# A change to a kernel

A Trainium2 kernel in raw Bass. Each change is traced through the code before it is run; then its result is given, and at the end why.

## The inputs

The reference program's inputs, by name, type and shape:

~~~text
x: float32 [1250, 1024]
src: int32 [20000]
dst: int32 [20000]
edge_type_8: int32 [20000]
L0_gnn_weight: float32 [8, 1024, 1024]
L0_gnn_root: float32 [1024, 1024]
L0_gnn_bias: float32 [1024]
L0_gnn_w_gate: float32 [2048, 1024]
L0_gnn_b_gate: float32 [1024]
L1_gnn_W: float32 [1024, 1024]
L1_gnn_b: float32 [1024]
~~~

## The kernel

This version passes the check below. Parts that the changes do not touch are left out, as marked.

~~~python
import concourse.bass as bass
from concourse import mybir
from contextlib import ExitStack
F32 = mybir.dt.float32
F32R = mybir.dt.float32r
F16 = mybir.dt.float16
BF16 = mybir.dt.bfloat16
I32 = mybir.dt.int32
I16 = mybir.dt.int16
ALU = mybir.AluOpType
ACT = mybir.ActivationFunctionType
AXIS_X = mybir.AxisListType.X
P = 128
N, D, R, E = 1250, 1024, 8, 20000
NT = (N + P - 1) // P
NPAD = NT * P
LAST = N - (NT - 1) * P
KT = D // P
HW = 512
EPART, ECOL = 125, E // 125
EROWS = ECOL // 2
NPAIR = (E // 2 + N // 2 + NT * (P - 1)) // P
ETILES = 2 * NPAIR
NKEY = NT * R
# ... lines 25 to 27 left out
UNITS_Y = 2 * R
TILES_BODY = 2 * NT
SUBSTEPS = 2 * TILES_BODY
YROWS = R * NPAD
NCOL = NPAD // 2
# ... lines 33 to 40 left out
PLACE_TILE = 19
PLACE_TILES = 5
# ... lines 43 to 49 left out
TURN0_STEP, TURN1_STEP = 412, 416
SUMS0_STEP, SUMS1_STEP = 219, 321
LEAD = 2
STEPS_GEMM = SUBSTEPS * (UNITS_Y + 4) // 2
STEPS_ALL = STEPS_GEMM + 2 * NT
def spread(start, end):
    steps = end - start
# ... lines 57 to 65 left out
        self.eng, self.sem, self.at = eng, sem, 0
    def link(self, ins):
        ins.then_inc(self.sem, 1)
        self.at = self.at + 1
        self.eng.wait_ge(self.sem, self.at)
# ... lines 71 to 77 stand in the diff
    hhi_d = dram("h_hi", (KT * P, D))
    hlo_d = dram("h_lo", (KT * P, D))
    rec_d = dram("records", (P * ETILES, 4), I32)
    edge_d = dram("edge_rows", (2, E), F16)
    ctx = ExitStack()
    with ctx:
# ... lines 84 to 86 left out
        for name, size in (("xt_hi", KT * NPAD * 4), ("xt_lo", KT * NPAD * 4), ("w_hi", 32 * KB), ("w_lo", 32 * KB),
# ... lines 88 to 91 left out
        def place(name, shape, dt, where, skip=0):
            return nc.alloc_sbuf_tensor_at(name, shape, dt, offset=at[where] + skip)
# ... lines 94 to 101 left out
        XHI = place("XHI", [P, KT * NPAD], F32R, "xt_hi")
        XLO = place("XLO", [P, KT * NPAD], F32R, "xt_lo")
        WHI = place("WHI", [P, 2 * KT * HW], F32R, "w_hi")
        WLO = place("WLO", [P, 2 * KT * HW], F32R, "w_lo")
        WORK = place("WORK", [P, 7 * D], F32, "work")
        SPHI = place("SPHI", [P, 2 * D], F32R, "split_hi")
        SPLO = place("SPLO", [P, 2 * D], F32R, "split_lo")
        STAGE = place("STAGE", [P, 2, HW], F32, "stage")
        ONEHOT = place("ONEHOT", [P, SLOTS, P], F32R, "onehot")
        xhi = XHI[:, :].rearrange("p (k n) -> p k n", k=KT)
        xlo = XLO[:, :].rearrange("p (k n) -> p k n", k=KT)
        rows_hi, rows_lo = (place(name, [P, KT * NPAD], F32, at_name)[:, :].rearrange("p (k n) -> p k n", k=KT)
                            for name, at_name in (("ROWS_HI", "xt_hi"), ("ROWS_LO", "xt_lo")))
        GCN = 2 * KT * HW
        gcn_hi = XHI[:, 0:GCN].rearrange("p (k n) -> p k n", k=KT)
        gcn_lo = XLO[:, 0:GCN].rearrange("p (k n) -> p k n", k=KT)
# ... lines 118 to 124 stand in the diff
        whi = WHI[:, :].rearrange("p (b k n) -> p b k n", b=2, k=KT)
        wlo = WLO[:, :].rearrange("p (b k n) -> p b k n", b=2, k=KT)
        hhi = WHI[:, :].rearrange("p (s n) -> p s n", s=KT)
# ... lines 128 to 130 left out
        HST_HI = place("HST_HI", [P, D], F32R, "stage")
        HST_LO = place("HST_LO", [P, D], F32R, "xt_hi", (UT + D) * 4)
        CIN = [place("CIN0", [P, NPAD], I16, "raw_w"), place("CIN1", [P, NPAD], I16, "stage")]
        U = WORK[:, 0:NT * HW].rearrange("p (g n) -> p g n", g=NT)
        COUNT = WORK[:, 0:NT * NPAD // 2].bitcast(I16).rearrange("p (g n) -> p g n", g=NT)
# ... lines 136 to 138 left out
        XIN = WORK[:, 5 * D:7 * D].rearrange("p (r n) -> p r n", r=2)
        ROOT = WORK[:, 6 * D:7 * D]
        USUM = place("USUM", [P, D], F32, "raw_w")[:, :]
# ... lines 142 to 145 left out
        GATE = [place("GATE", [P, D], F32, "split_hi", 4 * D)[:, :], WORK[:, 0:D]]
# ... lines 147 to 151 left out
        KEYHOT = place("KEYHOT", [P, 2, CHUNK, NKEY], F16, "split_hi")
# ... lines 153 to 156 left out
        DSTHOT = place("DSTHOT", [P, 4, NCOL], BF16, "split_hi")
        SRCHOT = place("SRCHOT", [P, 4, P], BF16, "split_hi", 4 * NCOL * 2)
        TALLY = place("TALLY", [P, 2, NCOL], I32, "split_lo")
        WORTH = place("WORTH", [P, ETILES], F32, "raw_w")
# ... lines 161 to 210 left out
        IDENT = small("IDENT", [P, P], F32)
        GROUP = small("GROUP", [1, NPAIR], I32)
        DINV = small("DINV", [P, NT], F32)
        SRC_LOC = place("SRC_LOC", [P, ETILES], F32, "early")
        CELL = place("CELL", [P, ETILES], F32, "early", 4 * ETILES)
        ADDR = place("ADDR", [EPART, ECOL], I32, "early", 8 * ETILES)
        COLS = place("COLS", [P, NCOL], F16, "early", 8 * ETILES + 4 * ECOL)
# ... lines 218 to 223 left out
        STATS = small("STATS", [P, 2, 6], F32)
# ... lines 225 to 230 left out
        PG = ctx.enter_context(nc.psum_tensor("PG", [P, 4, HW], F32))
        PM = ctx.enter_context(nc.psum_tensor("PM", [P, 4, HW], F32))
        def sem(name):
            return ctx.enter_context(nc.semaphore(name))
# ... lines 235 to 239 left out
        w_hi = sem("w_hi")
        w_split = sem("w_split")
        gemm_done = sem("gemm_done")
        evac_done = sem("evac_done")
        y_out = [sem(f"y_out{b}") for b in range(2)]
# ... lines 245 to 285 left out
        pair_done = sem("pair_done")
        pair_added = sem("pair_added")
        agg_out = sem("agg_out")
        u0_in = [sem(f"u0_in{b}") for b in range(4)]
        u0_summed = sem("u0_summed")
# ... lines 291 to 301 stand in the diff
        u_in = sem("u_in")
        gate_in = [sem(f"gate_in{b}") for b in range(2)]
        rows_in = sem("rows_in")
        gcn_in = [sem(f"gcn_in{c}") for c in range(4)]
# ... lines 306 to 343 left out
                return TANH_SECOND
            return TANH_ODD if t % 2 else TANH_MAIN
# ... lines 346 to 358 stand in the diff
            return 2 if t == 1 else 0
        def h_bank(t):
            return 0 if t == NT - 2 else 2
        def counts_of(d, b):
            if d == 0:
                return SPHI[:, 0:NPAD], SPLO[:, 0:NPAD]
            return XHI[:, b * NPAD:(b + 1) * NPAD], XLO[:, b * NPAD:(b + 1) * NPAD]
        def after(eng, s, value):
            if not (isinstance(value, int) and value <= 0):
                eng.wait_ge(s, value)
        @block.sync
        def _(sp):
            def load_slice(b, k, weight, h):
                sp.dma_start(wraw[:, b, k, :], weight[k * P:(k + 1) * P, h * HW:(h + 1) * HW]).then_inc(w_in[b][k], 16)
            def load_unit(n, b, weight, h):
                for k in range(KT):
                    sp.wait_ge(gemm_done, (n - 1) * NT + max(0, k - 1))
                    load_slice(b, k, weight, h)
            def load_x(t):
                if t >= 2:
                    sp.wait_ge(x_turned, 2 * (t - 1))
                rows = min(P, N - t * P)
                sp.dma_start(XIN[0:rows, t % 2, :], x[t * P:t * P + rows, :]).then_inc(x_in[t % 2], 16)
# ... lines 382 to 393 left out
            for h in range(2):
                for i in range(1 - h, R // 2):
                    for b in range(2):
                        weight = w_rel[bass.ds(2 * i + b, 1), :, :].rearrange("a p n -> (a p) n")
                        load_unit(2 * i + (b + h * R), b, weight, h)
            for n, (weight, h) in enumerate([(w_root, 0), (w_root, 1), (w_gate[D:2 * D], 0), (w_gate[D:2 * D], 1)]):
                load_unit(UNITS_Y + n, n % 2, weight, h)
# ... lines 401 to 407 stand in the diff
                after(sp, u_ready, t)
# ... lines 409 to 454 stand in the diff
                    sp.wait_ge(msg_split, 2 * NPAIR - 1)
                    sp.dma_start(USUM[:, 0:HW], agg_d[0:P, :]).then_inc(sums0_in, 16)
# ... lines 457 to 464 stand in the diff
            load_gate(1)
            load_u(3)
# ... lines 467 to 472 left out
            def load_c(d, b):
                after(sp, c_split, d - 1)
                sp.dma_start(CIN[b][:, :], count_d[:, bass.ds(d * NPAD, NPAD)]).then_inc(c_in[b], 16)
            def load_res(d, b):
                after(sp, out_ready, d - 1)
                sp.dma_start(res[b], x1_d[bass.ds(d * P, P), :]).then_inc(res_in[b], 16)
# ... lines 479 to 484 stand in the diff
                sp.dma_start(hlo[:, s, :].bitcast(F32), hlo_d[s * P:(s + 1) * P, :]).then_inc(h_in[s], 16)
            load_c(1, 1)
# ... lines 487 to 497 left out
        def _(pool):
# ... lines 499 to 553 left out
            pool.wait_ge(cells_added, NPAIR + AHEAD)
# ... lines 555 to 559 left out
            for run in range(2):
                for b in range(2):
                    pool.wait_ge(y_out[b], 16 * R * NT // 2 * (run + 1))
                pool.wait_ge(rows_free, run + 1)
                for tile in range(ETILES):
                    pair = tile // 2 + run * NPAIR
                    after(pool, msg_split if tile % 2 else pair_summed, pair - (SLOTS - 1))
                    pool.sem_inc(passed_pool, 1)
                    pool.indirect_dma_start(
                        out=raw[tile % (2 * SLOTS)], out_offset=None, in_=y_d[0:(run + 1) * YROWS, :],
                        in_offset=bass.IndirectOffsetOnAxis(ap=REC[:, tile, 0:1], axis=0),
                        bounds_check=(run + 1) * YROWS - 1, oob_is_err=False).then_inc(got[tile % (2 * SLOTS)], 16)
                if run == 0:
                    pool.wait_ge(pair_added, NPAIR)
# ... lines 574 to 587 stand in the diff
                nc.gpsimd.tensor_tensor(gcn_lo[:, k, cols], gcn_raw[:, k, cols], gcn_hi[:, k, cols].bitcast(F32),
                                        ALU.subtract).then_inc(gcn_split, 1)
            def rstd(t):
                pool.wait_ge(var_ready, t + 1)
                nc.gpsimd.tensor_tensor(RSTD[:, :], VAR[:, :], MINUS_HALF[:, 0:1], ALU.pow).then_inc(rstd_ready, 1)
            for k in range(KT // 2):
                gcn_low(0, k)
            rstd(0)
            for k in range(KT // 2, KT):
# ... lines 597 to 603 stand in the diff
        @block.tensor
        def _(pe):
            def turn_x(t):
# ... lines 607 to 609 left out
                for half in range(2):
                    g = 2 * t + half
                    bank = g % 4 if t < 4 else g % 2
                    after(pe, x_split, g - 3 if t < 5 else g - 1)
                    for j in range(4):
                        k = 4 * half + j
                        last = pe.transpose(PM[:, bank, j * P:(j + 1) * P], XIN[:, t % 2, k * P:(k + 1) * P], IDENT[:, :])
                    last.then_inc(x_turned, 1)
            def gemm(i, jt, b, first_unit=False):
                j, t = jt // NT, jt % NT
                q = i * TILES_BODY + jt
                bank = jt % 4
# ... lines 622 to 627 left out
                for k in range(4 * b, 4 * b + 4):
                    if first_unit and t == 0:
                        pe.wait_ge(w_split, k + 1)
                    for n, (lhs, rhs) in enumerate(((xhi, whi), (xhi, wlo), (xlo, whi))):
                        last = pe.matmul(PG[:, bank, :], lhs[:, k, t * P:(t + 1) * P], rhs[:, j % 2, k, :],
                                         start=(k == 0 and n == 0), stop=(k == KT - 1 and n == 2))
                if b == 1:
                    last.then_inc(gemm_done, 1)
            def count_pair(pair, n):
# ... lines 637 to 639 left out
                for e in range(2):
                    for h in range(2):
                        last = pe.matmul(PM[:, 2 * (n % 2) + h, 0:NCOL // 2], SRCHOT[:, (2 * n + e) % 4, :],
# ... lines 643 to 652 left out
            def turn_edges():
                pe.wait_ge(edge_cast, 1)
                pe.wait_ge(x_split, 2 * 4)
                for a in range(3):
                    for h in range(2):
                        last = pe.transpose(PM[0:EPART, 2, (2 * a + h) * EROWS:(2 * a + h + 1) * EROWS],
                                            EDGE_F[:, a, h * EPART:(h + 1) * EPART], IDENT[0:EROWS, 0:EROWS])
                last.then_inc(edge_turned, 1)
            def histogram(c):
                pe.wait_ge(chunk_ready, c + 1)
                after(pe, hist_taken, c)
                for e in range(CHUNK):
                    hot = LOCHOT[0:EPART, c % 2, e, :]
                    pe.matmul(PM[:, 2, e * NT:(e + 1) * NT], hot, GRPHOT[0:EPART, c % 2, e, :], start=True, stop=True)
                    last = pe.matmul(PM[:, 3, 0:NKEY], hot, KEYHOT[0:EPART, c % 2, e, :],
                                     start=(c == 0 and e == 0), stop=(c == CHUNKS - 1 and e == CHUNK - 1))
                last.then_inc(chunk_done, 1)
# ... lines 670 to 674 left out
            def look_up(c):
                pe.wait_ge(lanes_ready, c + 1)
                for e in range(CHUNK):
# ... lines 678 to 680 left out
                    for part in range(2):
                        last = pe.matmul(PM[:, 1 + e // 6, e % 6 * NKEY:(e % 6 + 1) * NKEY], hot, COUNT_16[:, part, :],
                                         start=(part == 0), stop=(part == 1))
                last.then_inc(looked_up, 1)
            def sort_matmuls(q):
# ... lines 686 to 691 left out
                c, part = divmod(q - PLACE_TILE, PLACE_TILES)
                if 0 <= c < CHUNKS and part == 1:
                    look_up(c)
            def turn_u0(t):
                pe.wait_ge(u0_summed, t + 1)
# ... lines 697 to 707 stand in the diff
                    pe.wait_ge(u0_split, t + 1)
# ... lines 709 to 720 stand in the diff
                        turn_u0(0)
                    gemm(s // SUBSTEPS, s % SUBSTEPS // 2, s % 2)
                    return
                t, h = divmod(s - STEPS_GEMM, 2)
# ... lines 725 to 727 left out
            def steps(start, end, pairs={}, pair_step=None):
                for s in range(start, end):
                    half_tile(s)
                    for pair in pairs.get(s, ()):
                        pair_step(pair, pair)
# ... lines 733 to 748 left out
            pe.wait_ge(cells_taken, NPAIR + AHEAD)
            pe.transpose(PM[:, 3, 0:P], DEG_MAX[:, 0:1].to_broadcast([P, P]), IDENT[:, :]).then_inc(deg_max_turned, 1)
            steps(RUN0_FROM, RUN1_FROM, RUN0_PAIRS, lambda pair, n: message_pair(pair, n % SLOTS, 0))
            steps(RUN1_FROM, TURN0_STEP, RUN1_PAIRS, lambda pair, n: message_pair(pair, n % SLOTS, 1))
            def turn_u(t):
                pe.wait_ge(u_ready, t + 1)
                after(pe, u_split, t)
                for k in range(KT // 2):
                    last = pe.transpose(PM[:, 0, k * P:(k + 1) * P], USUM[:, HW + k * P:HW + (k + 1) * P], IDENT[:, :])
                last.then_inc(u_turned, 1)
            def gate(t, h):
                bank = z_bank(t) + h
                pe.wait_ge(u_split, t + 1)
                if t < 2:
# ... lines 763 to 769 stand in the diff
                    s = h * (KT // 2) + k
                    if t == 0:
                        pe.wait_ge(w_split, (UNITS_Y + 5) * KT + s + 1)
                    for n, (lhs, rhs) in enumerate(((high, whi), (high, wlo), (low, whi))):
                        last = pe.matmul(PG[:, bank, :], lhs[:, k * P:(k + 1) * P], rhs[:, 1, s, :],
                                         start=(k == 0 and n == 0), stop=(k == KT // 2 - 1 and n == 2))
                if h == 1:
                    last.then_inc(z_done, 1)
            def turn_x1(t):
                pe.wait_ge(x1_ready, t + 1)
                after(pe, x1_split, t)
                for k in range(KT):
                    last = pe.transpose(PM[:, 2 + k // 4, (k % 4) * P:(k % 4 + 1) * P], X1[t % 2][:, k * P:(k + 1) * P], IDENT[:, :])
                last.then_inc(x1_turned, 1)
            def conv_in(t, h):
# ... lines 785 to 793 left out
                for k in range(KT):
                    if t == 0:
                        pe.wait_ge(gcn_split, h * KT + k + 1)
                    for n, (lhs, rhs) in enumerate(((high, gcn_hi), (high, gcn_lo), (low, gcn_hi))):
                        last = pe.matmul(PG[:, h_bank(t) + h, :], lhs[:, k * P:(k + 1) * P], rhs[:, k, h * HW:(h + 1) * HW],
                                         start=(k == 0 and n == 0), stop=(k == KT - 1 and n == 2))
                if h == 1:
                    last.then_inc(h_done, 1)
# ... lines 802 to 839 left out
            def conv(d, b, first):
# ... lines 841 to 844 left out
                for s in order:
# ... lines 846 to 856 left out
                    for n, part in enumerate(h_parts(s)):
                        for h in range(2):
                            last = pe.matmul(PG[:, 2 * b + h, :], c_hi[:, s * P:(s + 1) * P],
# ... lines 860 to 862 left out
            def conv_by_halves(d, b):
# ... lines 864 to 866 left out
                for h in range(2):
                    for s in range(KT + 2):
                        for n, part in enumerate(h_parts(s)):
                            last = pe.matmul(PG[:, 2 * b + h, :], c_hi[:, s * P:(s + 1) * P], part[:, h * HW:(h + 1) * HW],
# ... lines 871 to 886 left out
        def _(act):
            def x_high(t):
                for half in range(2):
                    g = 2 * t + half
                    act.wait_ge(x_turned, g + 1)
                    bank = g % 4 if t < 4 else g % 2
# ... lines 893 to 922 left out
            def scale_row(pair, slot, run):
                act.wait_ge(got[2 * slot], 16 * (run * NPAIR // SLOTS + pair // SLOTS + 1))
                nc.scalar.activation(raw[2 * slot], raw[2 * slot], ACT.Copy,
                                     scale=REC[:, 2 * pair, 1:2].bitcast(F32)).then_inc(row_scaled, 1)
            def msg_high(pair, slot, run):
                act.wait_ge(pair_summed, run * NPAIR + pair + 1)
                after(act, pair_done, run * NPAIR + pair + 1 - SLOTS)
                nc.scalar.activation(sp_hi[:, slot, :], raw[2 * slot + 1], ACT.Copy).then_inc(msg_hi, 1)
            def message(pair, run):
                if pair == 0:
                    scale_row(0, 0, run)
                if pair + 1 < NPAIR:
                    scale_row(pair + 1, (pair + 1) % SLOTS, run)
                msg_high(pair, pair % SLOTS, run)
            def take_counts(pair, n):
                act.wait_ge(cells_done, pair + (1 + AHEAD))
                act.wait_ge(cells_added, pair + (AHEAD - 1))
                nc.scalar.activation(TALLY[:, n % 2, :].rearrange("p (h n) -> p h n", h=2),
# ... lines 941 to 952 stand in the diff
                    evac(i, jt)
                if STEPS_GEMM - 2 <= s < STEPS_ALL - 2:
                    u0_high((s - STEPS_GEMM + 2) // 2)
# ... lines 956 to 967 stand in the diff
                                act.wait_ge(src_fields, 2)
                                src_hot(0)
                                src_hot(1)
                            take_counts(pair, pair)
                            if pair + 2 < NPAIR:
                                src_hot(pair + 2)
                        else:
                            message(pair, run)
# ... lines 976 to 992 left out
            def gcn_high(h):
                cols = slice(h * HW, (h + 1) * HW)
                for k in range(KT):
                    act.wait_ge(gcn_in[2 * h + k // (KT // 2)], 16)
                    nc.scalar.activation(gcn_hi[:, k, cols], gcn_raw[:, k, cols], ACT.Copy).then_inc(gcn_high_done, 1)
            def u_high(t):
# ... lines 999 to 1001 left out
                nc.scalar.activation(u_parts(t)[0], PM[:, 0, :], ACT.Copy).then_inc(u_hi, 1)
# ... lines 1003 to 1007 left out
            def h_high(t, d0, d1):
                act.wait_ge(h_done, t + 1)
                act.wait_ge(dinv_ready, 1)
                for half, d_ap in ((0, d0), (1, d1)):
                    nc.scalar.activation(d_ap, PG[:, h_bank(t) + half, :], ACT.Copy, scale=DINV[:, bass.ds(t, 1)]).then_inc(h_hi, 1)
            def x1_high(t):
# ... lines 1014 to 1020 left out
                for half in range(2):
                    nc.scalar.activation(x1_parts(t)[0][:, half * HW:(half + 1) * HW], PM[:, 2 + half, :], ACT.Copy).then_inc(x1_hi, 1)
                act.dma_start(x1_d[bass.ds(t * P, P), :], X1[t % 2]).then_inc(x1_out[t % 2], 16)
            def h_store(t):
                act.wait_ge(h_split, t + 1)
                act.dma_start(hhi_d[bass.ds(t * P, P), :], HST_HI[:, :].bitcast(F32)).then_inc(h_out, 16)
                act.dma_start(hlo_d[bass.ds(t * P, P), :], HST_LO[:, :].bitcast(F32)).then_inc(h_out, 16)
            def staged_h(t):
                if t == 0:
                    act.wait_ge(mixed, 2)
                after(act, h_out, t * 32)
                h_high(t, HST_HI[:, 0:HW], HST_HI[:, HW:D])
            u_high(0)
# ... lines 1034 to 1047 stand in the diff
            x1_high(0)
            gcn_high(1)
            for i in range(NT - 3):
# ... lines 1051 to 1066 left out
            def store(d, b, rows):
                act.wait_ge(out_ready, d + 1)
                if rows == P:
                    act.dma_start(out[bass.ds(d * P, P), :], result[b]).then_inc(out_done[b], 16)
                else:
                    act.dma_start(out[d * P:N, :], result[b][0:rows, :]).then_inc(out_done[b], 16)
# ... lines 1073 to 1080 left out
        def _(dve):
# ... lines 1082 to 1084 left out
            def x_low(t):
                for half in range(2):
# ... lines 1087 to 1090 left out
                    bank = g % 4 if t < 4 else g % 2
# ... lines 1092 to 1222 left out
            def sort_step(q):
# ... lines 1224 to 1244 left out
                elif q >= PLACE_TILE:
                    c, part = divmod(q - PLACE_TILE, PLACE_TILES)
# ... lines 1247 to 1258 left out
            def count_setup():
# ... lines 1260 to 1277 left out
                for g in range(NT):
                    last = V.tensor_copy(COUNT[:, g, g * P:(g + 1) * P], IDENT[:, :])
                link(last)
            def count_hot(pair, n):
                dve.wait_ge(cells_done, pair + (AHEAD - 1))
                for e in range(2):
                    s = (2 * n + e) % 4
                    tile = bass.ds(pair * 2 + e, 1)
                    last = V.tensor_scalar(DSTHOT[:, s, :], COLS[:, :], CELL[:, tile], WORTH[:, tile], ALU.is_equal, ALU.mult)
# ... lines 1287 to 1289 left out
            def count_add(pair, n):
# ... lines 1291 to 1293 left out
                V.tensor_tensor(acc, acc, TALLY[:, n % 2, :].bitcast(I16), ALU.add).then_inc(cells_added, 1)
                dve.wait_ge(cells_added, pair + 1 + AHEAD)
            def msg_sum(pair, slot, run):
                dve.wait_ge(got[2 * slot + 1], 16 * (run * NPAIR // SLOTS + pair // SLOTS + 1))
                dve.wait_ge(row_scaled, run * NPAIR + pair + 1)
                V.scalar_tensor_tensor(raw[2 * slot + 1], raw[2 * slot + 1], REC[:, 2 * pair + 1, 1:2].bitcast(F32),
                                       raw[2 * slot], ALU.mult, ALU.add).then_inc(pair_summed, 1)
                V.tensor_scalar(ONEHOT[:, slot, :], IOTA[:, 0:P], REC[:, 2 * pair, 2:3].bitcast(F32), None,
                                ALU.is_equal).then_inc(pair_ready, 1)
            def msg_low(pair, slot, run):
                dve.wait_ge(msg_hi, run * NPAIR + pair + 1)
                V.tensor_tensor(sp_lo[:, slot, :], raw[2 * slot + 1], sp_hi[:, slot, :].bitcast(F32),
                                ALU.subtract).then_inc(msg_split, 1)
            def msg_add(pair, n, run):
                g = group_of(pair)
                dve.wait_ge(pair_done, pair + (run * NPAIR + 1))
                acc = U[:, bass.ds(g, 1), :].rearrange("p a n -> p (a n)")
                V.tensor_tensor(acc, acc, PM[:, n % SLOTS, :], ALU.add).then_inc(pair_added, 1)
                dve.wait_ge(pair_added, pair + (run * NPAIR + 1))
            def count_step(pair):
# ... lines 1314 to 1316 left out
                if pair == NPAIR - 1:
# ... lines 1318 to 1322 left out
                msg_low(pair, pair % SLOTS, run)
            def last_adds(run):
                for pair in range(NPAIR - (SLOTS - 1), NPAIR):
# ... lines 1326 to 1353 stand in the diff
                        pair_step(pair)
                    if s % 2 == 0 and s % SUBSTEPS > 0:
                        w_low_next(s // SUBSTEPS, s % SUBSTEPS // 2 - 1)
                    if s >= STEPS_GEMM - 12:
                        upper_gate_work(s)
                    for pair in messages.get(s, ()):
                        message_step(pair, run)
# ... lines 1361 to 1381 left out
            for row in raw[:4]:
                last = V.memset(row, 0.0)
            last.then_inc(rows_free, 1)
# ... lines 1385 to 1394 left out
            V.tensor_scalar(REC[:, :, 0], REC[:, :, 0], float(YROWS), None, ALU.add).then_inc(rows_free, 1)
# ... lines 1396 to 1399 left out
            def make_u(t):
# ... lines 1401 to 1406 left out
                V.tensor_tensor(USUM[:, HW:D], U[:, t, :], ROOT[:, HW:D], ALU.add).then_inc(u_ready, 1)
            def u_low(t):
                high, low = u_parts(t)
                dve.wait_ge(u_hi, t + 1)
                V.tensor_tensor(low, PM[:, 0, :], high.bitcast(F32), ALU.subtract).then_inc(u_split, 1)
            def norm(y, ready, t):
                for h in range(2):
                    last = V.bn_stats(STATS[:, h, :], y[:, h * HW:(h + 1) * HW])
                link(last)
                norm_from_stats(y, ready, t)
            def norm_from_stats(y, ready, t):
                dve.sem_inc(passed_dve, 1)
                link(V.bn_aggr(MV[:, :], STATS[:, :, :].rearrange("p a b -> p (a b)")))
                V.tensor_scalar(VAR[:, :], MV[:, 1:2], EPS, None, ALU.add).then_inc(var_ready, 1)
                dve.wait_ge(rstd_ready, t + 1)
# ... lines 1422 to 1433 stand in the diff
            def less_rows(t):
                tanh = tanh_of(t)
                dve.wait_ge(tanh_done, t + 1)
                dve.wait_ge(rows_in, t * 16 + 16)
                link(V.tensor_tensor(tanh, tanh, XROWS, ALU.subtract))
            def blend(t):
                y, gate = X1[t % 2], GATE[t % 2]
                dve.wait_ge(z_read, t + 1)
                after(dve, x1_turned, t - 1)
                after(dve, x1_out[t % 2], t // 2 * 16)
                link(V.tensor_tensor(gate, gate, tanh_of(t), ALU.mult))
# ... lines 1445 to 1447 left out
            def h_low(t, high, low):
# ... lines 1449 to 1451 left out
                V.scalar_tensor_tensor(low[:, HW:D], PG[:, h_bank(t) + 1, :], sc, high[:, HW:D].bitcast(F32), ALU.mult,
                                       ALU.subtract).then_inc(h_split, 1)
            def x1_low(t):
# ... lines 1455 to 1457 left out
                V.tensor_tensor(low[:, HW:D], PM[:, 3, :], high[:, HW:D].bitcast(F32), ALU.subtract).then_inc(x1_split, 1)
# ... lines 1459 to 1462 left out
            steps(TURN0_STEP + 1, TURN1_STEP + 1)
            u_low(1)
            steps(TURN1_STEP + 1, STEPS_ALL + 2)
            make_u(2)
            gate_bias(0)
# ... lines 1468 to 1470 left out
            blend(0)
            gate_bias(1)
            make_z(1)
# ... lines 1474 to 1480 stand in the diff
                    u_low(3)
                else:
# ... lines 1483 to 1488 left out
                if i + 4 < NT:
                    x1_low(i + 1)
# ... lines 1491 to 1497 stand in the diff
            blend(NT - 1)
            h_low(NT - 3, HST_HI[:, :], HST_LO[:, :])
            x1_low(NT - 1)
            def counts_high(d, b):
# ... lines 1502 to 1505 left out
                after(dve, conv_done, d - 1)
                V.tensor_copy(counts_of(d, b)[0], CIN[b][:, :]).then_inc(c_high, 1)
            def counts_low(d, b):
                dve.wait_ge(c_high, d + 1)
                high, low = counts_of(d, b)
                V.tensor_tensor(low, CIN[b][:, :], high.bitcast(F32), ALU.subtract).then_inc(c_split, 1)
# ... lines 1512 to 1514 left out
            def finish(d, b):
# ... lines 1516 to 1521 left out
                for h in range(2):
                    last = V.scalar_tensor_tensor(y[:, h * HW:(h + 1) * HW], PG[:, 2 * b + h, :], DINV[:, bass.ds(d, 1)],
                                                  BIAS_GCN[:, h * HW:(h + 1) * HW], ALU.mult, ALU.add)
                last.then_inc(conv_read, 1)
# ... lines 1526 to 1529 left out
            def finish_halves(d, b):
# ... lines 1531 to 1533 left out
                for h in range(2):
# ... lines 1535 to 1539 left out
                    last = V.bn_stats(STATS[:, h, :], half)
# ... lines 1541 to 1578 left out
~~~

## The check

Each version is built for the chip and then run in the instruction-level simulator with its race detector on. The run must end, and the outputs must be finite and agree with the reference within bounds. A version can fail by a data race, a semaphore race, a deadlock, NaN or inf, wrong values, a read of memory that it has not written, or a refusal by the build. The simulator fills memory that was never written with NaN and refuses most reads of bytes that still belong to an earlier tile.

## Change 1, to the kernel above

~~~diff
--- before.py
+++ after.py
@@ -71,7 +71,7 @@
 def gnn_resnorm_kernel(nc, x, src, dst, edge_type, w_rel, w_root, b_root, w_gate, b_gate, w_gcn, b_gcn, out):
     def dram(name, shape, dt=F32):
         return nc.dram_tensor(name, shape, dt, kind="Internal").ap()
-    y_d = dram("y", ((UNITS_Y + 4) * NPAD, HW))
+    y_d = dram("y", ((UNITS_Y + 6) * NPAD, HW))
     agg_d = dram("agg", (NPAD, HW))
     x1_d = dram("x1", (NPAD, D))
     count_d = dram("edge_count", (P, NT * NPAD), I16)
@@ -118,7 +118,8 @@
         UT = GCN
         ut_hi, ut_lo = XHI[:, UT:UT + D], XLO[:, UT:UT + D]
         sp0_hi, sp0_lo = SPHI[:, 0:D], SPLO[:, 0:D]
-        BIAS_GATE = place("BIAS_GATE", [P, D], F32, "xt_lo", (UT + D) * 4)
+        BIAS_GATE = place("BIAS_GATE", [P, D], F32, "w_hi", 2 * D * 4)
+        GATE_UPPER = place("GATE_UPPER", [P, 2, D], F32, "w_hi")
         BIAS_GCN = place("BIAS_GCN", [P, D], F32, "xt_hi", 4 * NPAD * 4)
         wraw = place("WRAW", [P, 2 * KT * HW], F32, "w_lo")[:, :].rearrange("p (b k n) -> p b k n", b=2, k=KT)
         gcn_raw = place("GCNRAW", [P, GCN], F32, "xt_lo")[:, :].rearrange("p (k n) -> p k n", k=KT)
@@ -291,11 +292,9 @@
         u0_turned = sem("u0_turned")
         u0_hi = sem("u0_hi")
         u0_split = sem("u0_split")
-        z0_done = sem("z0_done")
-        z0_in = [sem(f"z0_in{b}") for b in range(3)]
-        z0_read = sem("z0_read")
-        z0_out = [sem(f"z0_out{b}") for b in range(2)]
-        Z0_STORED = (32 * (NT - 2), 64)
+        upper_done = sem("upper_done")
+        upper_taken = sem("upper_taken")
+        gate_set = sem("gate_set")
         bias_in = sem("bias_in")
         bias_gate_in = sem("bias_gate_in")
         sums0_in = sem("sums0_in")
@@ -346,13 +345,14 @@
         def u_parts(t):
             cols = slice(HW, D) if t == 1 else slice(0, HW)
             return SPHI[:, cols], SPLO[:, cols]
-        def node_slot(x_part, t, upper):
-            k = KT // 2 if upper else 0
-            return x_part[:, k:k + KT // 2, t * P:(t + 1) * P]
-        def z0_bank(t, h):
-            return 1 + (2 * t + h) % 3
-        def z0_slot(t, h):
-            return node_slot(rows_hi if h else rows_lo, t, True)
+        def turned_slot(x_part, t):
+            return x_part[:, KT // 2:KT, t * P:(t + 1) * P]
+        def row_slot(x_part, t):
+            if t < KT:
+                return x_part[:, t % 4, t // 4 * HW:(t // 4 + 1) * HW].rearrange("p (k n) -> p k n", k=2)
+            return x_part[:, 2 * (t - KT):2 * (t - KT) + 2, KT * P:NPAD]
+        def upper_bank(n):
+            return 1 + n % 3
         def x1_parts(t):
             return (sp0_hi, sp0_lo) if t == NT - 2 else (ut_hi, ut_lo)
         def z_bank(t):
@@ -401,7 +401,8 @@
             def load_gate_slice(b, s):
                 k, h = b * (KT // 2) + s % (KT // 2), s // (KT // 2)
                 sp.dma_start(wraw[:, b, s, :], w_gate[k * P:(k + 1) * P, h * HW:(h + 1) * HW]).then_inc(w_in[b][s], 16)
-            root_d, gate_d = (y_d[u * NPAD:(u + 2) * NPAD, :].rearrange("(h n) c -> n h c", h=2) for u in (UNITS_Y, UNITS_Y + 2))
+            root_d, gate_d, upper_d = (y_d[u * NPAD:(u + 2) * NPAD, :].rearrange("(h n) c -> n h c", h=2)
+                                       for u in (UNITS_Y, UNITS_Y + 2, UNITS_Y + 4))
             def load_root(t):
                 sp.dma_start(ROOT.rearrange("p (h n) -> p h n", h=2), root_d[bass.ds(t * P, P), :, :]).then_inc(u_in, 16)
             def load_u(t):
@@ -409,46 +410,42 @@
                 sp.dma_start(SUMS, agg_d[bass.ds(t * P, P), :]).then_inc(u_in, 16)
                 load_root(t)
             def load_gate(t):
-                sp.wait_ge(z0_out[t // (NT - 2)], Z0_STORED[t // (NT - 2)])
+                if t == 0:
+                    sp.wait_ge(pair_done, 2 * NPAIR)
+                    sp.wait_ge(upper_done, 2 * NT)
                 if t == 1:
                     sp.wait_ge(u_ready, 2)
+                for b in range(2):
+                    sp.wait_ge(y_out[b], 16 * ((UNITS_Y + 4) * NT // 2 + t + 1))
                 after(sp, mixed, t - 1)
-                sp.dma_start(GATE[t % 2].rearrange("p (h n) -> p h n", h=2), gate_d[bass.ds(t * P, P), :, :]).then_inc(gate_in[t % 2], 16)
+                for rows, part in ((GATE[t % 2], gate_d), (GATE_UPPER[:, t % 2, :], upper_d)):
+                    sp.dma_start(rows.rearrange("p (h n) -> p h n", h=2), part[bass.ds(t * P, P), :, :]).then_inc(gate_in[t % 2], 16)
             def load_rows(t):
                 after(sp, mixed, t)
                 rows = min(P, N - t * P)
                 sp.dma_start(XROWS[0:rows, :], x[t * P:t * P + rows, :]).then_inc(rows_in, 16)
             def load_u0(t):
-                sp.wait_ge(gemm_done, (UNITS_Y + 3) * NT + t + 1)
                 after(sp, u0_summed, t - 3)
-                sp.dma_start(node_slot(rows_hi, t, True),
-                             agg_d[t * P:(t + 1) * P, :].rearrange("p (k n) -> p k n", n=P)).then_inc(u0_in[t % 4], 16)
-                rows = y_d[(UNITS_Y * NT + t) * P:(UNITS_Y * NT + t + 1) * P, :]
-                sp.dma_start(node_slot(rows_lo, t, True), rows.rearrange("p (k n) -> p k n", n=P)).then_inc(u0_in[t % 4], 16)
-            def load_z0(t):
-                q = (UNITS_Y + 3) * NT + t
-                sp.wait_ge(u0_turned, t + 1)
-                after(sp, z0_read, 2 * (t - 3) + 1)
-                sp.wait_ge(y_out[t % 2], 16 * (q // 2 + 1))
-                for h in range(2):
-                    rows = y_d[((UNITS_Y + 2 + h) * NT + t) * P:((UNITS_Y + 2 + h) * NT + t + 1) * P, :]
-                    sp.dma_start(z0_slot(t, h), rows.rearrange("p (k n) -> p k n", n=P)).then_inc(z0_in[t % 3], 16)
+                for part, rows in ((rows_hi, agg_d[t * P:(t + 1) * P, :]),
+                                   (rows_lo, y_d[(UNITS_Y * NT + t) * P:(UNITS_Y * NT + t + 1) * P, :])):
+                    sp.dma_start(row_slot(part, t), rows.rearrange("p (k n) -> p k n", k=2)).then_inc(u0_in[t % 4], 16)
             for b in range(2):
                 sp.wait_ge(y_out[b], 16 * (UNITS_Y + 2) * NT // 2)
             sp.wait_ge(agg_out, 16)
             for t in range(NT):
+                sp.wait_ge(gemm_done, (UNITS_Y + 3) * NT + max(0, t - 1))
                 if t < KT:
-                    sp.wait_ge(gemm_done, (UNITS_Y + 3) * NT + max(0, t - 1))
                     load_gate_slice(0, t)
-                if t > 0:
-                    load_u0(t - 1)
-            load_z0(0)
-            load_u0(NT - 1)
-            for t in range(1, NT):
-                after(sp, z0_done, 2 * (t - 2))
-                if t <= KT:
-                    load_gate_slice(1, t - 1)
-                load_z0(t)
+                if t > 4:
+                    load_u0(t - 5)
+            for t in range(NT // 2):
+                sp.wait_ge(gemm_done, (UNITS_Y + 4) * NT)
+                load_u0(t + NT // 2)
+                load_gate_slice(1, t)
+            for t in range(NT // 2, NT):
+                sp.wait_ge(upper_done, 2 * (t - 2))
+                if t < KT:
+                    load_gate_slice(1, t)
                 if t == 5:
                     sp.wait_ge(msg_split, 2 * NPAIR - 2)
                     load_root(0)
@@ -457,8 +454,7 @@
                 if t == 7:
                     load_u(1)
             load_u(2)
-            for b in range(2):
-                sp.wait_ge(z0_out[b], Z0_STORED[b])
+            sp.wait_ge(upper_done, 2 * NT)
             sp.dma_start(BIAS_GATE[:, :], b_gate.partition_broadcast(P)).then_inc(bias_gate_in, 16)
             load_gate(0)
             load_rows(0)
@@ -479,6 +475,7 @@
             sp.wait_ge(tanh_done, NT)
             load_c(0, 0)
             sp.wait_ge(z_done, NT)
+            sp.wait_ge(gate_set, NT - 2)
             for s in range(KT):
                 sp.wait_ge(h_out, 32 * (s + 1))
                 sp.dma_start(hhi[:, s, :].bitcast(F32), hhi_d[s * P:(s + 1) * P, :]).then_inc(h_in[s], 16)
@@ -574,14 +571,21 @@
                     pool.dma_start(agg_d[0:NPAD, :].rearrange("(g p) n -> p g n", p=P), U).then_inc(agg_out, 16)
                     pool.wait_ge(agg_out, 16)
                     bias_into_sums(1)
-            pool.wait_ge(z0_done, 2 * NT)
-            for b in range(2):
-                pool.wait_ge(z0_out[b], Z0_STORED[b])
-            for h in range(2):
-                for c in range(2):
-                    rows = w_gcn[c * (D // 2):(c + 1) * (D // 2), h * HW:(h + 1) * HW]
-                    pool.dma_start(gcn_raw[:, c * (KT // 2):(c + 1) * (KT // 2), h * HW:(h + 1) * HW],
-                                   rows.rearrange("(k p) n -> p k n", p=P)).then_inc(gcn_in[2 * h + c], 16)
+            def load_gcn(h, c):
+                rows = w_gcn[c * (D // 2):(c + 1) * (D // 2), h * HW:(h + 1) * HW]
+                pool.dma_start(gcn_raw[:, c * (KT // 2):(c + 1) * (KT // 2), h * HW:(h + 1) * HW],
+                               rows.rearrange("(k p) n -> p k n", p=P)).then_inc(gcn_in[2 * h + c], 16)
+            pool.wait_ge(u0_turned, NT)
+            load_gcn(0, 0)
+            pool.wait_ge(upper_done, 2 * NT)
+            load_gcn(0, 1)
+            load_gcn(1, 0)
+            load_gcn(1, 1)
+            def gate_sum(t):
+                gate = GATE[t % 2]
+                pool.wait_ge(gate_in[t % 2], t // 2 * 32 + 32)
+                link(nc.gpsimd.tensor_tensor(gate, gate, GATE_UPPER[:, t % 2, :], ALU.add))
+                nc.gpsimd.tensor_tensor(gate, gate, BIAS_GATE[:, :], ALU.add).then_inc(gate_set, 1)
             def gcn_low(h, k):
                 pool.wait_ge(gcn_high_done, h * KT + k + 1)
                 cols = slice(h * HW, (h + 1) * HW)
@@ -597,7 +601,10 @@
                 gcn_low(0, k)
             for k in range(KT):
                 gcn_low(1, k)
-            for t in range(1, 2 * NT):
+            for t in range(2, NT):
+                gate_sum(t)
+                rstd(t - 1)
+            for t in range(NT - 1, 2 * NT):
                 rstd(t)
             pool.wait_ge(count_out, 16)
             pool.wait_ge(agg_out, 16)
@@ -697,11 +704,12 @@
                 after(pe, u0_split, t)
                 if t == 0:
                     pe.wait_ge(evac_done, (UNITS_Y + 4) * NT - 3)
+                slot = row_slot(rows_hi, t)
                 for k in range(KT // 2):
-                    last = pe.transpose(PG[:, 0, k * P:(k + 1) * P], node_slot(rows_hi, t, True)[:, k, :], IDENT[:, :])
+                    last = pe.transpose(PG[:, 0, k * P:(k + 1) * P], slot[:, k // 2, k % 2 * P:(k % 2 + 1) * P], IDENT[:, :])
                 last.then_inc(u0_turned, 1)
             def gate_upper(t, h):
-                n, bank = 2 * t + h, z0_bank(t, h)
+                n, bank = 2 * t + h, upper_bank(2 * t + h)
                 if n == 0:
                     pe.wait_ge(w_split, (UNITS_Y + 5) * KT)
                 if h == 0:
@@ -709,12 +717,12 @@
                 if n < 3:
                     pe.wait_ge(evac_done, (UNITS_Y + 4) * NT - 2 + n)
                 else:
-                    pe.wait_ge(z0_read, n - 2)
+                    pe.wait_ge(upper_taken, n - 2)
                 for k in range(KT // 2):
                     for m, (lhs, rhs) in enumerate(((xhi, whi), (xhi, wlo), (xlo, whi))):
-                        last = pe.matmul(PG[:, bank, :], lhs[:, k, t * P:(t + 1) * P], rhs[:, 0, h * (KT // 2) + k, :],
+                        last = pe.matmul(PG[:, bank, :], turned_slot(lhs, t)[:, k, :], rhs[:, 0, h * (KT // 2) + k, :],
                                          start=(k == 0 and m == 0), stop=(k == KT // 2 - 1 and m == 2))
-                last.then_inc(z0_done, 1)
+                last.then_inc(upper_done, 1)
             def half_tile(s):
                 if s < STEPS_GEMM:
                     if s == STEPS_GEMM - 2:
@@ -763,7 +771,7 @@
                     if bank == 0:
                         pe.wait_ge(u0_split, NT)
                     else:
-                        pe.wait_ge(z0_read, 2 * NT)
+                        pe.wait_ge(upper_taken, 2 * NT)
                 after(pe, z_read, t if t > 2 else t - 1)
                 high, low = u_parts(t)
                 for k in range(KT // 2):
@@ -941,12 +949,15 @@
                                      PM[:, 2 * (n % 2):2 * (n % 2) + 2, 0:NCOL // 2], ACT.Copy).then_inc(cells_taken, 1)
             def u0_high(t):
                 act.wait_ge(u0_turned, t + 1)
-                nc.scalar.activation(node_slot(xhi, t, False), PG[:, 0, :].rearrange("p (k n) -> p k n", n=P), ACT.Copy).then_inc(u0_hi, 1)
-            def store_z0(t):
-                act.wait_ge(z0_read, 2 * t + 2)
-                for h in range(2):
-                    rows = y_d[((UNITS_Y + 2 + h) * NT + t) * P:((UNITS_Y + 2 + h) * NT + t + 1) * P, :]
-                    act.dma_start(rows.rearrange("p (k n) -> p k n", n=P), z0_slot(t, h)).then_inc(z0_out[t // (NT - 2)], 16)
+                nc.scalar.activation(turned_slot(xhi, t), PG[:, 0, :].rearrange("p (k n) -> p k n", n=P), ACT.Copy).then_inc(u0_hi, 1)
+            def take_upper(n):
+                act.wait_ge(upper_done, n + 1)
+                act.wait_ge(y_out[n % 2], 16 * ((UNITS_Y + 4) * NT // 2 + n // 2))
+                nc.scalar.activation(STAGE[:, n % 2, :], PG[:, upper_bank(n), :], ACT.Copy).then_inc(upper_taken, 1)
+            def store_upper(n):
+                row = ((UNITS_Y + 4 + n % 2) * NT + n // 2) * P
+                act.wait_ge(upper_taken, n + 1)
+                act.dma_start(y_d[row:row + P, :], STAGE[:, n % 2, :]).then_inc(y_out[n % 2], 16)
             def tile_end(s):
                 i, jt = (s // 2 - 1) // TILES_BODY, (s // 2 - 1) % TILES_BODY
                 if s <= STEPS_GEMM:
@@ -956,12 +967,13 @@
                 w_high_next(i, jt)
                 if s <= STEPS_GEMM:
                     store_y(i, jt)
-                if s >= STEPS_GEMM + 6:
-                    store_z0((s - STEPS_GEMM - 6) // 2)
             def steps(start, end, pairs={}, run=None):
                 for s in range(start, end):
                     if s % 2 == 0:
                         tile_end(s)
+                    if s > STEPS_GEMM:
+                        take_upper(s - STEPS_GEMM - 1)
+                        store_upper(s - STEPS_GEMM - 1)
                     for pair in pairs.get(s, ()):
                         if run is None:
                             if pair == 0:
@@ -1034,14 +1046,10 @@
             tanh_u(0)
             steps(TURN0_STEP + 1, TURN1_STEP + 1)
             u_high(1)
+            steps(TURN1_STEP + 1, STEPS_ALL + 1)
             for b in range(2):
-                act.wait_ge(y_out[b], 16 * (UNITS_Y + 4) * NT // 2)
+                act.wait_ge(y_out[b], 16 * (UNITS_Y + 6) * NT // 2)
             tanh_u(1)
-            steps(TURN1_STEP + 1, STEPS_ALL)
-            for t in range(NT - 3, NT):
-                store_z0(t)
-            for b in range(2):
-                act.wait_ge(z0_out[b], Z0_STORED[b])
             u_high(2)
             gcn_high(0)
             tanh_u(2)
@@ -1326,28 +1334,19 @@
                     msg_add(pair, pair, run)
             def u0_sum(t):
                 dve.wait_ge(u0_in[t % 4], 32 * (t // 4 + 1))
-                rows = node_slot(rows_hi, t, True)
-                V.tensor_tensor(rows, rows, node_slot(rows_lo, t, True), ALU.add).then_inc(u0_summed, 1)
+                rows = row_slot(rows_hi, t)
+                V.tensor_tensor(rows, rows, row_slot(rows_lo, t), ALU.add).then_inc(u0_summed, 1)
             def u0_low(t):
                 dve.wait_ge(u0_hi, t + 1)
-                V.tensor_tensor(node_slot(xlo, t, False), PG[:, 0, :].rearrange("p (k n) -> p k n", n=P),
-                                node_slot(xhi, t, False).bitcast(F32), ALU.subtract).then_inc(u0_split, 1)
-            def z0_add(t, h):
-                dve.wait_ge(z0_done, 2 * t + h + 1)
-                if h == 0:
-                    dve.wait_ge(z0_in[t % 3], 32 * (t // 3 + 1))
-                slot = z0_slot(t, h)
-                V.tensor_tensor(slot, PG[:, z0_bank(t, h), :].rearrange("p (k n) -> p k n", n=P), slot, ALU.add).then_inc(z0_read, 1)
+                V.tensor_tensor(turned_slot(xlo, t), PG[:, 0, :].rearrange("p (k n) -> p k n", n=P),
+                                turned_slot(xhi, t).bitcast(F32), ALU.subtract).then_inc(u0_split, 1)
             def upper_gate_work(s):
-                t, odd = divmod(s - (STEPS_GEMM - 12), 2)
+                t, odd = divmod(s - (STEPS_GEMM - 7), 2)
                 if 0 <= t < NT and not odd:
                     u0_sum(t)
                 t, odd = divmod(s - (STEPS_GEMM - 2), 2)
                 if 0 <= t < NT and odd:
                     u0_low(t)
-                t, h = divmod(s - (STEPS_GEMM + 2), 2)
-                if 0 <= t < NT:
-                    z0_add(t, h)
             def steps(start, end, pairs={}, pair_step=None, messages={}, run=None):
                 for s in range(start, end):
                     for pair in pairs.get(s, ()):
@@ -1422,12 +1421,14 @@
                 V.tensor_scalar(y, y, MV[:, 0:1], RSTD[:, 0:1], ALU.subtract, ALU.mult).then_inc(ready, 1)
             def gate_bias(t):
                 gate = GATE[t % 2]
-                dve.wait_ge(gate_in[t % 2], t // 2 * 16 + 16)
+                dve.wait_ge(gate_in[t % 2], 32)
                 if t == 0:
                     dve.wait_ge(bias_gate_in, 16)
+                link(V.tensor_tensor(gate, gate, GATE_UPPER[:, t % 2, :], ALU.add))
                 link(V.tensor_tensor(gate, gate, BIAS_GATE[:, :], ALU.add))
             def make_z(t):
                 bank, gate = z_bank(t), GATE[t % 2]
+                after(dve, gate_set, t - 1)
                 dve.wait_ge(z_done, t + 1)
                 V.tensor_tensor(gate[:, 0:HW], PG[:, bank, :], gate[:, 0:HW], ALU.add)
                 V.tensor_tensor(gate[:, HW:D], PG[:, bank + 1, :], gate[:, HW:D], ALU.add).then_inc(z_read, 1)
@@ -1474,7 +1475,6 @@
             x1_low(0)
             make_u(3)
             for i in range(NT - 3):
-                gate_bias(i + 2)
                 make_z(i + 2)
                 if i == 0:
                     less_rows(1)
@@ -1491,7 +1491,6 @@
             less_rows(NT - 2)
             blend(NT - 2)
             x1_low(NT - 3)
-            gate_bias(NT - 1)
             make_z(NT - 1)
             x1_low(NT - 2)
             less_rows(NT - 1)
~~~

### Trace

1. Hunks in order.
   - `y_d` grows by two units.
   - `BIAS_GATE` moves to w_hi bytes 8192-12287, and new `GATE_UPPER` takes w_hi bytes 0-8191.
   - Semaphores z0_* give way to `upper_done`, `upper_taken`, `gate_set`.
   - `turned_slot` is x rows k 4-7. `row_slot` packs u0 rows into k 0-3. `upper_bank` is 1 + n%3.
   - SP: `upper_d`, `load_gate` with two DMAs, reordered `load_u0` and gate slices, a `gate_set` wait before the h loads.
   - Pool: `load_gcn` split, `gate_sum`, rstd reordered.
   - PE: slots and waits renamed.
   - ACT: `take_upper`/`store_upper` through STAGE, steps to STEPS_ALL + 1, `tanh_u(1)` later.
   - DVE: `z0_add` removed, u0_sum from step 393, gate_bias only for t 0 and 1.

2. Constants: NT=10, KT=8, STEPS_GEMM=400, STEPS_ALL=420. The last unit is unit 19, and its tile t ends at step 381+2t.

3. Do u0 rows land on x that unit 19 still reads? `row_slot` for t=0..3 is k=t, columns 0-511, node tiles 0-3. `load_u0(t - 5)` at t=5 follows gemm_done 190+4, so tiles 0-3 are done. At t=9 the wait is 198 and load_u0(4) takes k=0, columns 512-1023, tiles 4-7, all done. Rows 5-9 follow `(UNITS_Y + 4) * NT` = 200. Slots 8 and 9 are k 0-1 and 2-3 at columns 1024-1279, disjoint from the rest. Shapes are [P,2,256] on both DMA sides, and PE's `slot[:, k // 2, k % 2 * P:...]` picks the four 128-column blocks in order.

4. Does `turned_slot` hit live data? u0_high(0) writes k 4-7 of tile 0 after u0_turned 1, whose transpose is issued at step 398, behind unit 19 tile 0 on PE, and matmuls complete in order. Rows sit in k 0-3, so the two regions never meet.

5. u0 semaphores. u0_in[t%4] gets 32 per t; load t waits u0_summed t-3, so sum(t-4) has consumed the former value. u0_sum(t) runs at 393+2t and u0_low(t) at 399+2t. Sum(0) needs gemm_done 194, reached at PE step 387. Sum(5), at DVE step 403, needs gemm_done 200, reached at step 399. No circle.

6. Weight slices. WRAW lies on w_lo. Slices with b=0 follow gemm_done 190 (unit 18 over). Slices with b=1 follow 200. Slices 5, 6, 7 come at upper_done 6, 8, 10, earlier than before.

7. Banks. n=0,1,2 use banks 1,2,3 and wait evac_done 198,199,200; tiles 197,198,199 had jt%4 = 1,2,3. For n>=3, `upper_taken, n - 2` means take n-3 is done, the same bank. gate(0) bank 0 waits u0_split 10; banks 1 to 3 wait upper_taken 20.

8. STAGE. Each parity has 100 stores, so `take_upper(0)` waits y_out[0] >= 1600. n=2 waits 1616, n=19 waits y_out[1] >= 1600+144. store_upper waits upper_taken n+1 first. Rows are (20+n%2) units plus tile n//2, and `upper_d` reads them so. load_gate(t) waits 16*(100+t+1) on both parities. One store per parity is in flight, so the counts are not mixed.

9. Are all 20 taken? `if s > STEPS_GEMM` with s=401..420 gives n=0..19. ACT now also runs tile_end(420), calling w_high_next(10, 9). Its body is left out; DVE already made w_low_next(10, 9) through STEPS_ALL + 2, so no shown line gives it work.

10. Circle between ACT and PE? At s=400+2t ACT asks for turn t+1, having taken n up to 2t-2 at the previous step. PE's gate_upper n=2t+1 needs upper_taken 2t-1, exactly those. At s=412 ACT needs upper_done 12, issued at PE step 411, before turn_u(0). At 416 it needs 16, from step 415. `tanh_u(1)` then waits 16*110=1760 = 1600+160, reached by the ten stores of each parity. Later reuse of STAGE by HST_HI is behind that ACT wait.

11. Who owns w_hi bytes 0-12287? They are whi b=0 slices 0-5. BIAS_GATE and load_gate(0) both follow upper_done 20, and gate() reads `rhs[:, 1, s, :]`. The next writer is hhi, after z_done 10 and gate_set 8; gate_sum t=2..9 gives 8. DVE's gate_bias(0) and (1) precede z_read, which PE's later gates wait for.

12. GATE[0] lies on SPHI columns 1024-2047, message slots. The new `pair_done, 2 * NPAIR` closes them. GATE[1] lies on U tiles 0 and 1; u_ready 2 closes it.

13. gcn loads. load_gcn(0,0) writes XLO floats 0-3583; turned low parts begin at 5120. `u0_turned, NT` implies all row sums and transposes finished. k 4-7 and h=1 wait upper_done 20. ACT's gcn_hi writes follow each gcn_in.

14. Pool gate_sum lacks a wait on bias_gate_in. Is the bias read ordered? gate_in[0] 64 comes from load_gate(2), which waits mixed 1, from DVE's blend(0), after gate_bias(0) waited `bias_gate_in, 16`. For t=3, mixed 2 does the same. That chain also protects GATE and GATE_UPPER from overwriting. Counts t//2*32+32 match two DMAs each. The Pool operands are all SBUF fp32, legal there, and `link` waits between the two adds.

15. Pool order: gate_sum(2), rstd(1), ..., gate_sum(9), rstd(8), rstd(9..19); all 20 rstd appear once. gate_sum(t) needs mixed t-1, from blend(t-2), whose rstd is earlier. DVE's make_z(2) waits gate_set 1, behind gcn_high(1) on ACT. ACT reaches that after tanh_u(2) and x1_high(0), which need blend(0) and norm(0), both before make_z(2). No circle among printed lines. Whether `link` is bound in the Pool body is in left-out lines 499-553.

16. Values: x times the lower gate, plus u0 times gate rows 0-511 (upper), plus u1 times rows 512-1023 in gate(), plus bias. Each is added once.

17. Every changed access closes with a shown wait. The riskiest is Pool's read of BIAS_GATE and GATE_UPPER, closed by `after(sp, mixed, t - 1)` with `pool.wait_ge(gate_in[t % 2], ...)`. The remaining doubt is in left-out lines. The forecast is a pass.

Verdict before the run: it passes the check (chance of passing: 82 in 100).

### Result

The version passed the check.

## Why change 1 passed

A near version failed with a semaphore race:

~~~text
SemaphoreRace: Pool (I-3224) increments semaphore 189:gate_set from 2 to 3 and is not ordered after DVE (I-23738)'s wait for it >= 2, which can be met by DVE (I-23736) (incremented it to 2) and also by this update: on hardware the wait may pass after either.
~~~

From that version to this one:

~~~diff
--- before.py
+++ after.py
@@ -476,5 +476,5 @@
             load_c(0, 0)
             sp.wait_ge(z_done, NT)
-            sp.wait_ge(gate_set, NT)
+            sp.wait_ge(gate_set, NT - 2)
             for s in range(KT):
                 sp.wait_ge(h_out, 32 * (s + 1))
@@ -1426,8 +1426,8 @@
                     dve.wait_ge(bias_gate_in, 16)
                 link(V.tensor_tensor(gate, gate, GATE_UPPER[:, t % 2, :], ALU.add))
-                V.tensor_tensor(gate, gate, BIAS_GATE[:, :], ALU.add).then_inc(gate_set, 1)
+                link(V.tensor_tensor(gate, gate, BIAS_GATE[:, :], ALU.add))
             def make_z(t):
                 bank, gate = z_bank(t), GATE[t % 2]
-                dve.wait_ge(gate_set, t + 1)
+                after(dve, gate_set, t - 1)
                 dve.wait_ge(z_done, t + 1)
                 V.tensor_tensor(gate[:, 0:HW], PG[:, bank, :], gate[:, 0:HW], ALU.add)
~~~

The easiest place to break was `gate_set`, the count that tells DVE a gate tile is summed. In this version only Pool's `gate_sum(t)` increments it, for t = 2 to 9. DVE's `gate_bias` ends in `link(...)`, so its own wait covers its add for t = 0 and 1. `after(dve, gate_set, t - 1)` adds no wait for those two and asks for 1 at t = 2. SP's `NT - 2` equals Pool's 8 increments.

The near version ended `gate_bias` with `.then_inc(gate_set, 1)` and waited for `t + 1`. `make_z(1)` therefore waited for 2, meaning both DVE adds. Pool's tile-2 increment hangs on `after(sp, mixed, t - 1)`, likely on `blend(0)`, which DVE issues before `gate_bias(1)` and `make_z(1)`. Nothing orders it after that wait, or after the increment of `gate_bias(1)` that the wait counts.

The message states the deciding rule: a wait that one engine's increment should meet must not be one that another's increment can also meet when that increment is ordered neither after the wait nor after the increments the wait counted. It names Pool (I-3224), raising the count from 2 to 3, and DVE (I-23736) and (I-23738). On a chip, DVE might then read `gate` before its bias add has landed. The Trainium skill's VectorE page says that the DRAIN does not make such a same-engine read safe. That outcome was not run.

The trace in hindsight. The forecast was right. Steps 11, 14 and 15 carry it: 8 Pool increments match SP's wait, and `make_z(2)` waits for 1. They never ask whether a second engine increments `gate_set`, the risk the near version exposed. Step 17 instead names Pool's reads of `BIAS_GATE` and `GATE_UPPER` as riskiest.

The recounts hold: 1760 = 1600 + 160, take steps 401 to 420, floats 0 to 3583, 20 `rstd` calls.

Step 9 rested on the body of `w_high_next`, and step 15 on where `link` is bound for Pool; both were flagged. Steps 14 and 15 took `mixed` to be incremented in `blend`, in left-out lines and not flagged. The pass settles, for the simulator, the Pool `link` and the extra `tile_end(420)`.

To carry over. When work moves from one engine to another along with its semaphore, check that no second engine still makes an increment of that semaphore that can also meet a wait meant for the first engine's increments, without being ordered after that wait or after the increments it counted. Recompute every waited count for the remaining incrementer.
